# A change to a kernel

A Trainium2 kernel in raw Bass. Each change is traced through the code before it is run; then its result is given, and at the end why.

## The inputs

From the reference program:

~~~python
kernel_name = 'mk_early_fusion_d1_tok_img1024_r4_623484'
~~~

The reference program's inputs, by name, type and shape:

~~~text
x: float32 [64, 3, 96, 96]
txt: float32 [64, 32, 256]
L0_tok_W_lin: float32 [256, 768]
L0_tok_b_lin: float32 [256]
L0_tok_class_token: float32 [1, 1, 256]
L0_tok_position_embeddings: float32 [1, 37, 256]
L0_attn_w_qkv: float32 [256, 768]
L0_attn_w_out: float32 [256, 256]
L0_attn_b_out: float32 [256]
L0_ffn_norm1_w: float32 [256]
L0_ffn_Wq: float32 [256, 256]
L0_ffn_Wk: float32 [256, 64]
L0_ffn_Wv: float32 [256, 64]
L0_ffn_Wo: float32 [256, 256]
L0_ffn_norm2_w: float32 [256]
L0_ffn_router_w: float32 [256, 8]
L0_ffn_router_b: float32 [8]
L0_ffn_W1: float32 [8, 256, 1024]
L0_ffn_b1: float32 [8, 1024]
L0_ffn_W2: float32 [8, 256, 1024]
L0_ffn_b2: float32 [8, 1024]
L0_ffn_W3: float32 [8, 1024, 256]
L0_ffn_b3: float32 [8, 256]
~~~

## The kernel

This version passes the check below. Parts that the changes do not touch are left out, as marked.

~~~python
import numpy as np
import concourse.bass as bass
from concourse import mybir
from contextlib import ExitStack, contextmanager
F32 = mybir.dt.float32
BF16 = mybir.dt.bfloat16
U32 = mybir.dt.uint32
F32R = mybir.dt.float32r
ALU = mybir.AluOpType
ACT = mybir.ActivationFunctionType
AX = mybir.AxisListType
B = 64
D = 256
KC = D // 128
# ... lines 15 to 19 left out
SP_ = SEQ + 1
ROWS = B * SP_
NT = ROWS // 128
ET = (NPATCH + 2) // 2
NPAIR = (SEQ - 1) // 2
WT = NPAIR // 2
H = 16
HD = 16
G = 4
KV6 = 6
E = 8
FF = 1024
FC = FF // 128
WP = FC
W3P = 4
EARLY = 3
# ... lines 36 to 48 stand in the diff
        yield 2 * p + lo
def each_tile(eng, lo, hi, body):
    body(lo, lo % 2)
    body(lo + 1, (lo + 1) % 2)
    end = lo + 2 + (hi - lo - 2) // 2 * 2
    with pairs(eng, lo + 2, end) as i:
        body(i, lo % 2)
        body(i + 1, (lo + 1) % 2)
    if end < hi:
        body(hi - 1, (hi - 1) % 2)
class Chain:
    def __init__(self, eng, sem, per_tile):
        self.eng, self.sem, self.per_tile, self.n = eng, sem, per_tile, per_tile
    def tile(self, i):
        assert self.n == self.per_tile
        self.base, self.n = i * self.per_tile, 0
    def __call__(self, ins):
        ins.then_inc(self.sem, 1)
        self.n += 1
        assert self.n <= self.per_tile
        self.eng.wait_ge(self.sem, self.base + self.n)
# ... lines 70 to 85 left out
def program(nc, xp, emb, txt, w_lin, w_qkv, w_out, b_out, cnt, ident_h, mask_h, rope_h,
            n1w, wq, wk, wv, wo, n2w, rw, rb, w1, b1, w2, b2, w3, b3, route_h, expert_h, out):
    ctx = ExitStack()
    def dram(name, shape):
        return nc.dram_tensor(name, shape, F32).ap()
# ... lines 91 to 93 left out
    xs_d = dram("xs_d", [MT * R, XC])
# ... lines 95 to 100 left out
    with ctx:
        def sb(name, shape, dt=F32):
            return ctx.enter_context(nc.sbuf_tensor(name, shape, dt))
        def carve(region, *shape):
            n = int(np.prod(shape[1:]))
            ap = region[0][0:shape[0], region[1]:region[1] + n]
            region[1] += n
            assert region[1] <= region[0].shape[-1]
            if len(shape) == 2:
                return ap
            names = "abcd"[:len(shape) - 1]
            return ap.rearrange(f"p ({' '.join(names)}) -> p {' '.join(names)}", **dict(zip(names, shape[1:])))
        def sem(name):
            return ctx.enter_context(nc.semaphore(name))
        bank = [ctx.enter_context(nc.psum_tensor(f"bank{i}", [128, 512], F32)) for i in range(8)]
        @contextmanager
        def over():
            with ExitStack() as own:
                yield lambda name, shape, dt=F32: own.enter_context(nc.sbuf_tensor(name, shape, dt))
        with over() as own:
            w12 = [own(f"w12_{s}", [128, 2 * KC, FF])[:] for s in range(2)]
            w3s = [own(f"w3s{s}", [128, FC, D])[:] for s in range(2)]
        with over() as own:
            w12l = [own(f"w12l{s}", [128, 2 * KC, FF], F32R)[:] for s in range(2)]
            w3l = [own(f"w3l{s}", [128, FC, D], F32R)[:] for s in range(2)]
            w12h = [own(f"w12h{s}", [128, 2 * KC, FF], F32R)[:] for s in range(2)]
            w3h = [own(f"w3h{s}", [128, FC, D], F32R)[:] for s in range(2)]
# ... lines 128 to 133 stand in the diff
        wqkv_sb = sb("wqkv_sb", [128, KC, 3 * D])
        wout_sb = sb("wout_sb", [128, KC, D])
        bout_sb = sb("bout_sb", [1, D])
        cnt_sb = sb("cnt_sb", [1, 3, 128])
        rope_sb = sb("rope_sb", [128, 2, SP_])
        n1w_sb = sb("n1w_sb", [128, 2])
        rope_e = sb("rope_e", [128, 2, SP_])
        rope_o = sb("rope_o", [128, 2, SP_])
        wq_sb = sb("wq_sb", [128, KC, 4, 128])
        wk_sb = sb("wk_sb", [128, KC, 128])
        wv_sb = sb("wv_sb", [128, KC, G * HD])
        wo_sb = sb("wo_sb", [128, KC, D])
        n2w_sb = sb("n2w_sb", [128, D])
        rw_sb = sb("rw_sb", [128, KC, E])
        rb_sb = sb("rb_sb", [128, E])
        mask_f = sb("mask_f", [SP_, SP_])
        mask_b = sb("mask_b", [SP_, G, SP_], BF16)
        ident_b = sb("ident_b", [128, 128], BF16)
# ... lines 152 to 160 stand in the diff
        s_const = sem("s_const")
        s_setup = sem("s_setup")
        s_zero = sem("s_zero")
        s_zeroed = sem("s_zeroed")
        s_fill = sem("s_fill")
        ab = [mem, 0]
        h_sb = carve(ab, 128, NT, D)
        u_sb = carve(ab, 128, NT, D)
        region_b = [mem, ab[1]]
        xin = [carve(ab, 128, PC, 128) for s in range(2)]
        erow = [sb(f"erow{s}", [4, 128 + D]) for s in range(2)]
# ... lines 172 to 176 left out
        qkv = [carve(ab, 128, 3 * D) for s in range(2)]
# ... lines 178 to 183 left out
        kvw = [carve(ab, 128, KV6, 2 * D) for s in range(2)]
        qw = [carve(ab, 128, 2, D) for s in range(2)]
        prod = carve(ab, 128, 2 * KV6 * D)
# ... lines 187 to 192 left out
        ow = [carve(ab, 128, 2, D) for s in range(2)]
# ... lines 194 to 196 left out
        ac = [carve(region_b, 128, 2, D) for s in range(2)]
        resc = [carve(region_b, 128, D) for s in range(2)]
        oT = [carve(ab, 128, D) for s in range(2)]
        usl = [carve(ab, 128, 2, D) for s in range(2)]
        lst = [sb(f"lst{s}", [128, 6]) for s in range(2)]
        lmv = [sb(f"lmv{s}", [128, 2]) for s in range(2)]
        lr = [sb(f"lr{s}", [128, 6]) for s in range(2)]
        l_tr, l_oT, l_mm, l_h1, l_mv, l_rs, l_u = (
            sem(n) for n in ("l_tr", "l_oT", "l_mm", "l_h1", "l_mv", "l_rs", "l_u"))
        l_st = [sem(f"l_st{s}") for s in range(2)]
        l_ch, l_cp = sem("l_ch"), sem("l_cp")
        xg = [carve(region_b, SP_, 2, D) for s in range(2)]
# ... lines 209 to 216 stand in the diff
        pT = [carve(region_b, SP_, G, SP_) for s in range(2)]
        rec = carve(region_b, SP_, 4, G)
        og = [carve(region_b, SP_, 2, D) for s in range(2)]
        b_in = [sem(f"b_in{s}") for s in range(2)]
# ... lines 221 to 227 stand in the diff
        ssq = [carve(region_b, 128, 1) for s in range(2)]
        r3 = [carve(region_b, 128, 2) for s in range(2)]
        x2 = [carve(region_b, 128, D) for s in range(2)]
        x2T = [carve(region_b, 128, D) for s in range(2)]
        lg_all = sb("lg_all", [128, NT, E])
        topv_all = sb("topv_all", [128, NT, 2])
        topi_all = sb("topi_all", [128, NT, 2])
        c_in = [sem(f"c_in{s}") for s in range(2)]
        c_tr, c_aT, c_mm, c_h2, c_sq, c_rs, c_x2, c_res, c_xtr, c_x2T, c_rt, c_lg = (
            sem(n) for n in ("c_tr", "c_aT", "c_mm", "c_h2", "c_sq", "c_rs", "c_x2", "c_res", "c_xtr", "c_x2T", "c_rt",
# ... lines 238 to 243 stand in the diff
        tinc = sb("tinc", [128, NT, E])
        slotv = sb("slotv", [128, NT, E])
        cmp = sb("cmp", [128, E, 36])
        ntile = sb("ntile", [128, E])
        tend = sb("tend", [128, E])
        base_e = sb("base_e", [128, E])
        ecmp = sb("ecmp", [1, MT, E])
        eidx = sb("eidx", [1, MT])
        eidx_u = sb("eidx_u", [1, MT], U32)
        slot_f = sb("slot_f", [128, 2, NT])
        wts = sb("wts", [128, 2, NT])
# ... lines 255 to 257 left out
        xsc = [carve(region_b, 128, 2, 2 * XC) for s in range(2)]
# ... lines 259 to 262 left out
        b1s = [carve(region_m, 128, FC) for s in range(2)]
        b2s = [carve(region_m, 128, FC) for s in range(2)]
        b3s = [carve(region_m, 128, D) for s in range(2)]
        xm = [carve(region_m, 128, 2, XC) for s in range(2)]
        sil = [carve(region_m, 128, R) for s in range(2)]
        hT = [carve(region_m, 128, R) for s in range(2)]
        ym = [carve(region_m, 128, 2, D) for s in range(2)]
# ... lines 270 to 283 left out
        def need(eng, s, v):
            if not (isinstance(v, int) and v <= 0):
                eng.wait_ge(s, v)
# ... lines 287 to 293 left out
        CONSTS = [(wout_sb[:], w_out), (bout_sb[:], b_out), (cnt_sb[:], cnt), (rope_sb[:], rope_h),
                  (n1w_sb[:], n1w), (wq_sb[:], wq), (wk_sb[:], wk), (wv_sb[:], wv), (wo_sb[:], wo),
                  (n2w_sb[:], n2w.partition_broadcast(128)), (rw_sb[:], rw),
                  (rb_sb[:], rb.partition_broadcast(128)), (mask_f[:], mask_h), (route_f[:], route_h),
                  (expc[:], expert_h)]
        @block.sync
        def _(sp):
# ... lines 301 to 328 left out
            for dst, src in FIRST[:2]:
                sp.dma_start(dst, src).then_inc(s_first, 16)
# ... lines 331 to 338 left out
            for dst, src in CONSTS:
                sp.dma_start(dst, src).then_inc(s_const, 16)
# ... lines 341 to 352 left out
            def step(j, s, normed, patches):
# ... lines 354 to 368 left out
                if not isinstance(j, int) or 2 <= j < 2 + MT * R // 128 // ZR:
                    sp.dma_start(xs_d[bass.ds((j - 2) * ZR * 128, ZR * 128), :].rearrange("(p r) n -> p r n", p=128),
# ... lines 371 to 388 left out
            with pairs(sp, 2, NGRP) as g:
                b_step(g, 0)
                b_step(g + 1, 1)
            store_b(NGRP - 2, 0)
            store_b(NGRP - 1, 1)
            stored(sp, b_st, 0, NGRP)
# ... lines 395 to 420 left out
            def load_w12(j, s):
                ex = expert(j)
                for n, w in enumerate((w1, w2)):
                    sp.dma_start(w12[s][:, n * KC:(n + 1) * KC, :],
# ... lines 425 to 459 left out
        def _(pe):
            psE = [bank[0][:, 0:D], bank[1][:, 0:D]]
            psT = [bank[2][:, 0:D], bank[3][:, 0:D]]
            psQ = [(bank[4], bank[5]), (bank[6], bank[7])]
            pe.wait_ge(s_first, 16 * len(FIRST))
            def transposes(dst, src):
                for c in range(KC):
                    last = pe.transpose(dst[:, c * 128:(c + 1) * 128], src[:, c * 128:(c + 1) * 128], ident[:])
# ... lines 468 to 480 left out
            def project(i, s):
                pe.wait_ge(a_xnT, i + 1)
                need(pe, a_qkv, i - 1)
                for n, (lo, hi) in enumerate(((0, 512), (512, 768))):
                    for c in range(KC):
                        last = pe.matmul(psQ[s][n][:, 0:hi - lo], xnT[s][:, c * 128:(c + 1) * 128],
                                         wqkv_sb[:, c, lo:hi], start=(c == 0), stop=(c == KC - 1))
# ... lines 488 to 508 left out
            def l_part(j, s):
# ... lines 510 to 515 left out
                for q in range(2):
                    pe.wait_ge(l_oT, 2 * j + q + 1)
                    need(pe, l_h1, 2 * j + q - 1)
                    for c in range(KC):
# ... lines 520 to 530 left out
                    turn(2 * j + 6 + n, n)
                for n in range(normed):
                    project(2 * j + 6 + n, n)
                for n in range(patches):
                    embed(2 * j + 8 + n, n)
            steps(pe, step)
            l_part(WT - 1, 0)
            pe.wait_ge(l_h1, NT - 1)
            pe.wait_ge(a_qkv, NT)
            pe.wait_ge(s_setup, 1)
            psA, psB, psO, psP = bank[:4]
            psX = psA
# ... lines 543 to 549 stand in the diff
                        last = pe.transpose(psX[:, o:o + SP_], xg[s][:, m, par:D:2], ident[0:SP_, 0:SP_])
                last.then_inc(b_xt, 1)
            def qkv_b(g, s):
                pe.wait_ge(b_rope, g + 1)
                for i in range(4):
                    ps = (psA, psB)[i // 2]
                    for c in range(KC):
                        pe.matmul(ps[:, (i % 2) * 2 * SP_:(i % 2 + 1) * 2 * SP_], wq_sb[:, c, i, :], xr[:, c, :],
                                  start=(c == 0), stop=(c == KC - 1))
                for c in range(KC):
                    pe.matmul(psA[:, 4 * SP_:6 * SP_], wk_sb[:, c, :], xr[:, c, :],
                              start=(c == 0), stop=(c == KC - 1))
                for m in range(2):
                    for c in range(KC):
                        last = pe.matmul(psB[0:SP_, 4 * SP_ + m * 64:4 * SP_ + (m + 1) * 64],
                                         xr[:, c, m * SP_:(m + 1) * SP_], wv_sb[:, c, :],
                                         start=(c == 0), stop=(c == KC - 1))
                last.then_inc(b_qkv, 1)
            def scores(g, s, u):
# ... lines 569 to 580 stand in the diff
                pe.wait_ge(b_e, n + 1)
                need(pe, b_pt, n)
                for gr in range(G):
                    last = pe.transpose(psP[0:SP_, gr * SP_:(gr + 1) * SP_], p_sb[u % 4][:, gr, :],
                                        ident[0:SP_, 0:SP_])
                last.then_inc(b_t, 1)
            def values(g, s, u):
                n = 8 * g + u
                pe.wait_ge(b_pt, n + 1)
                if u % 4 == 0:
                    need(pe, b_on, 2 * g + u // 4)
                for gr in range(G):
                    o = (u % 4 * G + gr) * (HD + 1)
                    last = pe.matmul(psO[0:SP_, o:o + HD + 1], pT[u % 2][:, gr, :], v1[s][:, u // 4, gr, :],
# ... lines 595 to 601 left out
            def group(g, s, first=False, last=False):
                for u in range(U):
# ... lines 604 to 612 left out
                    if u == X_TURN and not last:
                        x_turn(g + 1, 1 - s)
                    if u == PROJECT and not last:
# ... lines 616 to 618 left out
            with pairs(pe, 2, NGRP - 2) as g:
                group(g, 0)
                group(g + 1, 1)
            group(NGRP - 2, 0)
            group(NGRP - 1, 1, last=True)
            values(NGRP - 1, 1, U - 1)
            pe.wait_ge(b_on, 2 * NGRP)
            psXT = [bank[4][:, 0:D], bank[5][:, 0:D]]
            psL = [bank[6][:, 0:E], bank[7][:, 0:E]]
# ... lines 628 to 632 left out
            def c_project(i, s):
                pe.wait_ge(c_aT, i + 1)
                need(pe, c_h2, i - 1)
                for c in range(KC):
                    last = pe.matmul(psE[s], aT[s][:, c * 128:(c + 1) * 128], wo_sb[:, c, :],
                                     start=(c == 0), stop=(c == KC - 1))
# ... lines 639 to 643 left out
            def c_route(i, s):
                pe.wait_ge(c_x2T, i + 1)
                need(pe, c_lg, i - 1)
                for c in range(KC):
                    last = pe.matmul(psL[s], x2T[s][:, c * 128:(c + 1) * 128], rw_sb[:, c, :],
                                     start=(c == 0), stop=(c == KC - 1))
# ... lines 650 to 682 left out
            pe.matmul(bank[0][:, 0:NT * E], tri_b[:], om, start=True, stop=True)
            pe.matmul(bank[1][:, 0:NT * E], ones_b[:], om, start=True, stop=True).then_inc(d_cnt, 1)
            pe.wait_ge(d_slot, 1)
            psM = [bank[0], bank[1]]
            psH = [bank[2 + k] for k in range(4)]
            psY = [bank[6], bank[7]]
            def m_turn(j, s):
                pe.wait_ge(m_x[s], ((j - s) // 2 + 1) * 16 if isinstance(j, int) else (j - s) * 8 + 16)
                need(pe, m_xT, j - 1)
                for c in range(KC):
# ... lines 693 to 696 left out
            def three(ps, wh, wl, xh, xl):
                parts = [(c, w, x) for c in range(len(wh)) for w, x in ((wh, xh), (wh, xl), (wl, xh))]
                for q, (c, w, x) in enumerate(parts):
                    last = pe.matmul(ps, w[c], x[c],
                                     start=(q == 0), stop=(q == len(parts) - 1))
                return last
            def m_up(j, s):
                pe.wait_ge(m_xT, j + 1)
                for k in range(FC):
                    pe.wait_ge(m_wlo, WP * j + k + 1)
                    need(pe, m_hT, FC * j + k - 3)
                    for n in range(2):
                        wh, wl = ([w[s][:, n * KC + c, k * 128:(k + 1) * 128] for c in range(KC)]
                                  for w in (w12h, w12l))
                        xh, xl = ([x[:, c * R:(c + 1) * R] for c in range(KC)] for x in (xmh, xml))
                        last = three(psH[k % 4][:, n * R:(n + 1) * R], wh, wl, xh, xl)
                    last.then_inc(m_h, 1)
            def m_down(j, s):
                need(pe, m_yo, j - 1)
                pe.wait_ge(m_w3lo, W3P * (j + 1))
                for m in range(2):
                    parts = [(k, h, w) for k in range(FC) for h, w in ((hTh, w3h[s]), (hTh, w3l[s]), (hTl, w3h[s]))]
                    for q, (k, h, w) in enumerate(parts):
# ... lines 720 to 729 left out
            each_tile(pe, 0, MT - 1, m_step)
# ... lines 731 to 733 left out
        def _(act):
            psT = [bank[2][:, 0:D], bank[3][:, 0:D]]
            psE = [bank[0][:, 0:D], bank[1][:, 0:D]]
            def h0_out(i, s):
                act.wait_ge(a_emb, i + 1)
                apart(act)
                rows = slice(0, B if isinstance(i, int) and i == ET - 1 else 128)
                act.copy(h_sb[rows, bass.ds(i, 1), :].rearrange("p o n -> p (o n)"), psE[s][rows, :])\
# ... lines 742 to 748 left out
            def l_norm(i, s, dst):
# ... lines 750 to 754 left out
                act.activation(dst, h, ACT.Identity, bias=lr[s][:, 5:6], scale=lr[s][:, 3:4]).then_inc(l_u, 1)
# ... lines 756 to 759 left out
            def a_turned(i, s):
                act.wait_ge(a_tr, i + 1)
                need(act, a_mm, i - 1)
                act.copy(xnT[s][:], psT[s]).then_inc(a_xnT, 1)
            def qkv_out(i, s):
                act.wait_ge(a_mm, i + 1)
                need(act, a_st[s], (i - s) * 16)
                act.copy(qkv[s][:, 0:512], bank[4 + 2 * s][:, :])
                act.copy(qkv[s][:, 512:768], bank[5 + 2 * s][:, 0:D]).then_inc(a_qkv, 1)
# ... lines 769 to 796 left out
            def l_turned(i, q):
                act.wait_ge(l_tr, i + 1)
                need(act, l_mm, i - 1)
                act.copy(oT[q][:], psT[q]).then_inc(l_oT, 1)
# ... lines 801 to 815 left out
                    qkv_out(2 * j + 6 + n, n)
                for n in range(patches):
                    h0_out(2 * j + 8 + n, n)
            steps(act, step)
            l_turned(2 * WT - 2, 0)
            l_turned(2 * WT - 1, 1)
            l_norms(WT - 1, 0)
            act.wait_ge(l_st[1], 32 * (WT // 2))
            l_norm(NT - 1, 0, usl[1][:, 0])
            psA, psB = bank[0], bank[1]
            psP = bank[3]
# ... lines 827 to 837 stand in the diff
            def b_exp(g, u):
                n = 8 * g + u
                act.wait_ge(b_p, n + 1)
                p = p_sb[u % 4][:].rearrange("p g k -> p (g k)")
                act.activation(p, p, ACT.Exp, scale=float(HD) ** -0.5).then_inc(b_e, 1)
            def b_pT(g, u):
                n = 8 * g + u
                act.wait_ge(b_t, n + 1)
                need(act, b_pv, n - 1)
                act.copy(pT[u % 2][:].rearrange("p g k -> p (g k)"), psP[0:SP_, 0:CW]).then_inc(b_pt, 1)
            def b_group(g, s, first=False, last=False):
                for u in range(U):
# ... lines 850 to 857 left out
                    if u == KEEP and not last:
# ... lines 859 to 864 left out
            with pairs(act, 2, NGRP - 2) as g:
                b_group(g, 0)
                b_group(g + 1, 1)
            b_group(NGRP - 2, 0)
            b_group(NGRP - 1, 1, last=True)
            b_pT(NGRP - 1, U - 1)
            psXT = [bank[4][:, 0:D], bank[5][:, 0:D]]
            def c_aTe(i, s):
                act.wait_ge(c_tr, i + 1)
                need(act, c_mm, i - 1)
                act.copy(aT[s][:], psT[s]).then_inc(c_aT, 1)
# ... lines 876 to 880 left out
            def c_x2Te(i, s):
                act.wait_ge(c_x2, i + 1)
                apart(act)
                act.copy(u_sb[:, bass.ds(i, 1), :].rearrange("p o n -> p (o n)"), x2[s][:])
                act.wait_ge(c_xtr, i + 1)
                need(act, c_rt, i - 1)
                act.copy(x2T[s][:], psXT[s]).then_inc(c_x2T, 1)
# ... lines 888 to 905 left out
            def s_tile(i, s, q):
                rows = xsc[s][:, q].rearrange("p (k n) -> p k n", k=2)
                act.copy(rows[:, :, 0:D], u_sb[:, bass.ds(i, 1), :].to_broadcast([128, 2, D]))
                act.copy(rows[:, :, D:XC], meta[:, bass.ds(i, 1), :, :].rearrange("p o k n -> p (o k) n"))
                for k in range(2):
                    last = act.copy(idx[s][q][k][:], slot_f[:, k, bass.ds(i, 1)])
# ... lines 912 to 917 left out
            each_tile(act, 0, WT, s_pair)
            act.wait_ge(s_out[1], 64 * (WT // 2))
            s_tile(NT - 1, 1, 0)
            psM = [bank[0], bank[1]]
            def m_silu(j, s, k):
# ... lines 923 to 926 left out
                act.activation(sil[k % 2][:], bank[2 + k % 4][:, 0:R], ACT.Silu, bias=b1s[s][:, k:k + 1])\
                   .then_inc(m_sil, 1)
            def m_hhigh(j, k):
# ... lines 930 to 932 left out
                act.copy(hTh[:, k, :], hT[k % 2]).then_inc(m_hh, 1)
            def m_in(j, s):
                act.wait_ge(m_tr, j + 1)
                act.copy(xmh, psM[s][:, :]).then_inc(m_xh, 1)
            def w12_high(j, s, p):
                if p == 0:
                    act.wait_ge(m_w12[s], (j - s) * 16 + 32)
                cols = slice(p * FF // WP, (p + 1) * FF // WP)
                act.copy(w12h[s][:, :, cols], w12[s][:, :, cols]).then_inc(m_whi, 1)
            def w3_high(j, s, p):
                if p == 0:
                    act.wait_ge(m_w3[s], (j - s) * 8 + 16)
                rows = slice(p * FC // W3P, (p + 1) * FC // W3P)
                act.copy(w3h[s][:, rows, :], w3s[s][:, rows, :]).then_inc(m_w3hi, 1)
# ... lines 947 to 971 left out
            each_tile(act, 0, MT - 1, m_tile)
# ... lines 973 to 975 left out
        def _(pool):
# ... lines 977 to 980 left out
            ca = Chain(pool, a_cp, 2)
            def a_scale(i, s):
# ... lines 983 to 986 left out
                ca(nc.gpsimd.tensor_scalar(r1[s][:, 0:1], mv[s][:, 1:2], 1e-5, None, ALU.add))
                ca(nc.gpsimd.tensor_tensor(r1[s][:, 1:2], r1[s][:, 0:1], half[:, 0:1], ALU.pow))
                apart(pool)
                nc.gpsimd.tensor_scalar(r1[s][:, 2:3], r1[s][:, 1:2], mv[s][:, 0:1], -1.0, ALU.mult, ALU.mult)\
# ... lines 991 to 993 left out
            cl = Chain(pool, l_cp, 2)
            def l_scale(i, s):
# ... lines 996 to 999 left out
                nc.gpsimd.tensor_scalar(lr[s][:, 0:1], lmv[s][:, 1:2], 1e-5, None, ALU.add)
                cl(nc.gpsimd.tensor_scalar(lr[s][:, 1:2], lmv[s][:, 1:2], 1.0 + 1e-6, 1e-11, ALU.mult, ALU.add))
                cl(nc.gpsimd.tensor_tensor(lr[s][:, 2:4], lr[s][:, 0:2], half[:], ALU.pow))
                apart(pool)
                nc.gpsimd.tensor_scalar(lr[s][:, 4:6], lr[s][:, 2:4], lmv[s][:, 0:1], -1.0, ALU.mult, ALU.mult)\
                  .then_inc(l_rs, 1)
            cw = Chain(pool, w_cp, 2)
            def w_weights(j):
# ... lines 1008 to 1012 left out
                cw(g.tensor_tensor(smax[:], erec[:], expc[:, edge:edge + 2].unsqueeze(2).to_broadcast([128, 2, 32]),
                                   ALU.mult))
                cw(g.tensor_tensor(ew[:], ew[:], smax[:].unsqueeze(3).to_broadcast([128, 2, 32, 4]), ALU.mult))
                apart(pool)
                g.tensor_copy(w6[:, :, 0:2], ew[:, 0, :, 0:2])
                g.tensor_copy(w6[:, :, 4:6], ew[:, 1, :, 2:4])
                g.tensor_tensor(w6[:, :, 2:4], ew[:, 0, :, 2:4], ew[:, 1, :, 0:2], ALU.add).then_inc(w_wt, 1)
            def step(j, s, normed, patches):
                if isinstance(j, int) and j == 0:
                    pool.wait_ge(s_const, 16 * len(CONSTS))
                    nc.gpsimd.tensor_copy(zero[:, :, XC - 1], expc[:, pad_rows:pad_rows + ZR]).then_inc(s_fill, 1)
                for n in range(normed):
                    a_scale(2 * j + 6 + n, n)
                w_weights(j)
                if not (isinstance(j, int) and j < 1):
                    l_scale(2 * j - 2, 0)
                    l_scale(2 * j - 1, 1)
# ... lines 1030 to 1035 stand in the diff
                pool.wait_ge(c_sq, i + 1)
                need(pool, c_x2, i - 1)
                apart(pool)
                cc(nc.gpsimd.tensor_scalar(r3[s][:, 0:1], ssq[s][:], 1.0 / D, 1e-6, ALU.mult, ALU.add))
                nc.gpsimd.tensor_tensor(r3[s][:, 1:2], r3[s][:, 0:1], half[:, 0:1], ALU.pow).then_inc(c_rs, 1)
                need(pool, c_st[s], (i - s) * 8)
                apart(pool)
                nc.gpsimd.tensor_tensor(resc[s][:].unsqueeze(1), h2c[s][:].unsqueeze(1), h_sb[:, bass.ds(i, 1), :],
                                        ALU.add).then_inc(c_res, 1)
            each_tile(pool, 0, NT, c_tile)
            pool.wait_ge(d_slot, 1)
            pool.wait_ge(s_zeroed, 16 * (MT * R // 128 // ZR + 2))
            def s_tile(i, s, q):
                pool.wait_ge(s_row, i + 1)
                apart(pool)
                for k in range(2):
                    nc.gpsimd.indirect_dma_start(
                        out=xs_d[:, :], out_offset=bass.IndirectOffsetOnAxis(ap=idx[s][q][k][:], axis=0),
                        in_=xsc[s][:, q, k * XC:(k + 1) * XC], in_offset=None).then_inc(s_out[s], 16)
# ... lines 1055 to 1057 left out
            each_tile(pool, 0, WT, s_pair)
            s_tile(NT - 1, 1, 0)
            stored(pool, c_st, 0, NT)
            def m_rows(j, s):
# ... lines 1062 to 1065 left out
                for m in range(2):
                    nc.gpsimd.tensor_copy(idm[s][m][:], xm[s][:, m, XC - 1:XC])
                nc.gpsimd.tensor_copy(wm[s][:], xm[s][:, :, D]).then_inc(m_meta, 1)
            def m_add(j, s):
# ... lines 1070 to 1073 left out
                for m in range(2):
                    nc.gpsimd.indirect_dma_start(
                        out=out_f[:, :], out_offset=bass.IndirectOffsetOnAxis(ap=idm[s][m][:], axis=0),
                        in_=ym[s][:, m], in_offset=None, compute_op=ALU.add).then_inc(o_st[s], 16)
# ... lines 1078 to 1081 left out
            each_tile(pool, 0, MT - 1, m_step)
            m_add(MT - 1, 1)
        @block.vector
        def _(dve):
            v = nc.vector
            psE = [bank[0][:, 0:D], bank[1][:, 0:D]]
            ca = Chain(dve, a_ch, 1)
# ... lines 1089 to 1101 left out
            cl = Chain(dve, l_ch, 1)
# ... lines 1103 to 1108 left out
            def l_add(i, s):
# ... lines 1110 to 1112 left out
                v.tensor_tensor(h, psE[s].unsqueeze(1), h, ALU.add).then_inc(l_h1, 1)
# ... lines 1114 to 1116 left out
            cw = Chain(dve, w_ch, 6)
            def w_tile(j, s, l_adds, stats):
# ... lines 1119 to 1122 left out
                cw(v.tensor_tensor(pv, qw[s].unsqueeze(2).to_broadcast([128, 2, KV6, D]),
                                   kk.unsqueeze(1).to_broadcast([128, 2, KV6, D]), ALU.mult))
                cw(v.tensor_reduce(sc[:].rearrange("p q h k -> p q k h"),
                                   prod.rearrange("p (q k h d) -> p q k h d", q=2, k=KV6, h=H), AX.X, ALU.add))
                win = bass.AP(sc[:].tensor, sc[:].offset, [list(sc[:].ap[0]), [2, 2], [KV6, 32], [1, 4]])
                cw(v.tensor_reduce(smax[:], win, AX.X, ALU.max))
                v.tensor_tensor(ew[:], win, smax[:].unsqueeze(3).to_broadcast([128, 2, 32, 4]), ALU.subtract)\
# ... lines 1130 to 1132 left out
                cw(v.tensor_reduce(esum[:], ew[:], AX.X, ALU.add))
# ... lines 1134 to 1138 left out
                for q in range(2):
                    pq = prod[:, q * KV6 * D:(q + 1) * KV6 * D].rearrange("p (h d k) -> p h d k", h=H, d=HD)
                    vv = kvw[s][:, :, D:2 * D].rearrange("p k (h d) -> p h d k", h=H)
                    wv_ = w6[:, q * H:(q + 1) * H, :].unsqueeze(2).to_broadcast([128, H, HD, KV6])
                    last = v.tensor_tensor(pq, vv, wv_, ALU.mult)
                cw(last)
                v.tensor_reduce(ow[s][:].rearrange("p q n -> p (q n)"),
                                prod.rearrange("p (n k) -> p n k", k=KV6), AX.X, ALU.add).then_inc(w_o, 1)
# ... lines 1147 to 1152 left out
                        l_add(2 * j - 1, 1)
                def stats():
                    if isinstance(j, int) and j == 6:
                        dve.wait_ge(a_txt, 32)
                    for n in range(normed):
                        i = 2 * j + 6 + n
                        a_stats(i, n, i < ET if isinstance(j, int) else patches > 0)
                w_tile(j, s, l_adds, stats)
            steps(dve, step)
            l_add(2 * WT - 2, 0)
            l_add(2 * WT - 1, 1)
            cl.tile(NT - 1)
# ... lines 1165 to 1172 stand in the diff
            v.tensor_copy(tri_b[:], route_f[:, 0:128])
            v.tensor_copy(ones_b[:], route_f[:, 128:256])
            for n in range(2):
                v.tensor_scalar(rope_e[:, n, :], rope_sb[:, n, :], n1w_sb[:, 0:1], None, ALU.mult)
            v.tensor_scalar(rope_o[:, 0, :], rope_sb[:, 1, :], n1w_sb[:, 1:2], -1.0, ALU.mult, ALU.mult)
# ... lines 1178 to 1196 stand in the diff
                dve.wait_ge(b_s, 8 * g + u + 1)
                v.tensor_reduce(pmax[u % 4][:], scores(u), AX.X, ALU.max).then_inc(b_mx, 1)
            def b_sub(g, u):
                n = 8 * g + u
                dve.wait_ge(b_mx, n + 1)
                need(dve, b_t, n - 3)
                v.tensor_tensor(p_sb[u % 4][:], scores(u), pmax[u % 4][:].unsqueeze(2).to_broadcast([SP_, G, SP_]),
                                ALU.subtract).then_inc(b_p, 1)
            def b_norm(g, s, m):
                dve.wait_ge(b_pv, 8 * g + 4 * m + 4)
                if m == 0:
                    need(dve, b_st[s], (g - s) * 8)
                o4 = psO[0:SP_, 0:4 * G * (HD + 1)].rearrange("p (i g d) -> p i g d", i=4, g=G)
                v.reciprocal(rec[:], o4[:, :, :, HD]).then_inc(b_rc, 1)
                dve.wait_ge(b_rc, 2 * g + m + 1)
                dst = og[s][:, m, :].rearrange("p (g i d) -> p i g d", g=G, i=4)
# ... lines 1213 to 1218 stand in the diff
                    if u < U - 1:
                        b_max(g, u + 1)
                    elif not last:
                        b_max(g + 1, 0)
                    b_sub(g, u)
                    if u == 6:
                        b_norm(g, s, 0)
                    if u == 2 and not first:
# ... lines 1227 to 1232 stand in the diff
                b_group(g, 0)
                b_group(g + 1, 1)
            b_group(NGRP - 2, 0)
            b_group(NGRP - 1, 1, last=True)
            b_norm(NGRP - 1, 1, 1)
            psL = [bank[6][:, 0:E], bank[7][:, 0:E]]
            def c_h(i, s):
                dve.wait_ge(c_mm, i + 1)
                need(dve, c_res, i - 1)
                need(dve, c_x2, i - 1)
                v.tensor_tensor(h2c[s][:].unsqueeze(1), psE[s].unsqueeze(1), u_sb[:, bass.ds(i, 1), :], ALU.add)\
                 .then_inc(c_h2, 1)
            def c_norm(i, s):
# ... lines 1246 to 1248 left out
                v.scalar_tensor_tensor(x2[s][:], h2c[s][:], r3[s][:, 1:2], n2w_sb[:], ALU.mult, ALU.mult)\
                 .then_inc(c_x2, 1)
            def c_logits(i, s):
                dve.wait_ge(c_rt, i + 1)
                v.tensor_tensor(lg_all[:, bass.ds(i, 1), :], psL[s].unsqueeze(1), rb_sb[:].unsqueeze(1), ALU.add)\
# ... lines 1254 to 1260 left out
            each_tile(dve, 1, NT, c_step)
# ... lines 1262 to 1264 left out
            cd = Chain(dve, d_ch, 64)
# ... lines 1266 to 1268 left out
            reverse = expc[:, rev:rev + E].unsqueeze(1).to_broadcast(per_expert)
            for k in range(2):
                cd(v.tensor_reduce(topv_all[:, :, k], lg_all[:], AX.X, ALU.max))
                cd(v.tensor_tensor(slotv[:], lg_all[:], topv_all[:, :, k].unsqueeze(2).to_broadcast(per_expert),
                                   ALU.is_equal))
                cd(v.tensor_tensor(slotv[:], slotv[:], reverse, ALU.mult))
                cd(v.tensor_reduce(topi_all[:, :, k], slotv[:], AX.X, ALU.max))
                cd(v.tensor_tensor(oh[:, k], reverse, topi_all[:, :, k].unsqueeze(2).to_broadcast(per_expert),
                                   ALU.is_equal))
                if k == 0:
                    cd(v.scalar_tensor_tensor(lg_all[:], oh[:, 0], -3.0e38, lg_all[:], ALU.mult, ALU.add))
            v.tensor_tensor(om_b[:], oh[:, 0], oh[:, 1], ALU.add).then_inc(d_oh, 1)
            v.tensor_tensor(tdiff[:], topv_all[:, :, 1], topv_all[:, :, 0], ALU.subtract).then_inc(d_w, 1)
            dve.wait_ge(d_w, 2)
            cd(v.tensor_scalar(wts[:, 1], tdiff[:], 1.0, None, ALU.add))
            cd(v.reciprocal(wts[:, 0], wts[:, 1]))
            cd(v.tensor_tensor(wts[:, 1], wts[:, 0], tdiff[:], ALU.mult))
            dve.wait_ge(d_cnt, 1)
            cd(v.tensor_copy(tcnt[:], bank[1][:, 0:NT * E].rearrange("p (t e) -> p t e", e=E)))
            for e in range(E):
                cd(v.tensor_tensor_scan(tinc[:, :, e], route_f[:, 128:128 + NT], tcnt[:, :, e], 0.0, ALU.mult, ALU.add))
            cd(v.tensor_tensor(cmp[:], tinc[:, NT - 1, :].unsqueeze(2).to_broadcast([128, E, 36]),
                               expc[:, E:E + 36].unsqueeze(1).to_broadcast([128, E, 36]), ALU.is_gt))
            cd(v.tensor_reduce(ntile[:], cmp[:], AX.X, ALU.add))
            cd(v.tensor_tensor_scan(tend[:], route_f[:, 128:128 + E], ntile[:], 0.0, ALU.mult, ALU.add))
            cd(v.tensor_tensor(base_e[:], tend[:], ntile[:], ALU.subtract))
            cd(v.tensor_scalar(base_e[:], base_e[:], float(R), None, ALU.mult))
            cd(v.tensor_tensor(ecmp[:], expc[0:1, E + 36:E + 36 + MT].unsqueeze(2).to_broadcast([1, MT, E]),
                               tend[0:1, :].unsqueeze(1).to_broadcast([1, MT, E]), ALU.is_ge))
            cd(v.tensor_reduce(eidx[:], ecmp[:], AX.X, ALU.add))
            v.tensor_scalar(eidx_u[:], eidx[:], float(E - 1), None, ALU.min).then_inc(d_exp, 1)
            cd(v.tensor_tensor(slotv[:], bank[0][:, 0:NT * E].rearrange("p (t e) -> p t e", e=E), tinc[:], ALU.add))
            cd(v.tensor_tensor(slotv[:], slotv[:], tcnt[:], ALU.subtract))
            cd(v.tensor_tensor(slotv[:], slotv[:], base_e[:].unsqueeze(1).to_broadcast([128, NT, E]), ALU.add))
            for k in range(2):
                cd(v.tensor_tensor(oh[:, k], oh[:, k], slotv[:], ALU.mult))
                cd(v.tensor_reduce(slot_f[:, k], oh[:, k], AX.X, ALU.add))
            for k in range(2):
                cd(v.tensor_copy(meta[:, :, k, 0], wts[:, k]))
                cd(v.tensor_copy(meta[:, :, k, 1], expc[:, row_numbers:row_numbers + NT]))
            dve.sem_inc(d_slot, 1)
            psM = [bank[0], bank[1]]
            def rest(dst, whole, high):
                return v.tensor_tensor(dst, whole, high.bitcast(F32), ALU.subtract)
# ... lines 1313 to 1323 left out
            def m_hidden(j, s, k):
                dve.wait_ge(m_sil, FC * j + k + 1)
                need(dve, m_hl, FC * j + k - 1)
                v.scalar_tensor_tensor(hT[k % 2], bank[2 + k % 4][:, R:2 * R], b2s[s][:, k:k + 1],
                                       sil[k % 2][:], ALU.add, ALU.mult).then_inc(m_hT, 1)
# ... lines 1329 to 1331 left out
            def m_yout(j, s):
# ... lines 1333 to 1335 left out
                v.tensor_tensor(ym[s][:], bank[6 + s][:, :].rearrange("p (m n) -> p m n", m=2),
                                b3s[s][:].unsqueeze(1).to_broadcast([128, 2, D]), ALU.add).then_inc(m_yo, 1)
# ... lines 1338 to 1356 left out
            each_tile(dve, 0, MT - 1, m_tile)
            m_tile(MT - 1, 1, last=True)
            m_yout(MT - 1, 1)
def kernel(**inputs):
    import concourse.bacc as _bacc
    from concourse.bass_utils import run_bass_kernel_spmd as _run
    f = np.float32
    g = {k: np.asarray(v) for k, v in inputs.items()}
    def order(tiles):
        return [4 * (i // 2) + i % 2 + 2 * h if i < NT - 1 else i * 2 + h for i in range(tiles) for h in range(2)]
    x = g["x"].reshape(B, 3, 6, 16, 6, 16).transpose(2, 4, 1, 3, 5, 0).reshape(NPATCH, PATCH, B)
    xp = np.zeros((2 * ET + 2, PATCH, B), f)
    xp[1:1 + NPATCH] = x
    xp = xp[order(ET)].reshape(ET, 2, PC, 128, B).transpose(0, 3, 2, 1, 4).reshape(ET, 128, PC, 128)
    sel = np.zeros((ET, 4, 2, B), f)
# ... lines 1372 to 1375 left out
    pos = np.zeros((2 * ET + 2, D), f)
    pos[:1 + NPATCH] = g["L0_tok_position_embeddings"][0]
    rows = np.zeros((ET, 4, D), f)
    rows[:, 0:2] = pos[order(ET)].reshape(ET, 2, D)
    rows[:, 2] = g["L0_tok_b_lin"]
    rows[:, 3] = g["L0_tok_class_token"][0, 0]
    emb = np.concatenate([sel.reshape(ET, 4, 128), rows], 2)
    tx = np.zeros((SP_, B, D), f)
    tx[1 + NPATCH:SEQ] = g["txt"].transpose(1, 0, 2)
    tx = tx[order(NT)[2 * (ET - 1):]].reshape(NT - ET + 1, 128, D).transpose(1, 0, 2)
    def chunks(w):
        return np.ascontiguousarray(w.reshape(-1, 128, w.shape[-1]).transpose(1, 0, 2))
    cnt = np.full((1, 3, 2, B), 2.0, f)
    cnt[:, 0, 0] = cnt[:, 2, 1] = 1.0
    theta = (f(1.0) / np.power(f(10000.0), np.arange(128, dtype=f) / f(128))).astype(f)
# ... lines 1391 to 1406 stand in the diff
    arrays = [
        ("xp", xp), ("emb", emb), ("txt", tx),
        ("w_lin", chunks(g["L0_tok_W_lin"].T)), ("w_qkv", chunks(g["L0_attn_w_qkv"])),
        ("w_out", chunks(g["L0_attn_w_out"])), ("b_out", g["L0_attn_b_out"].reshape(1, D)),
        ("cnt", cnt.reshape(1, 3, 128)), ("ident_h", np.eye(128, dtype=f)),
        ("mask_h", np.triu(np.full((SP_, SP_), MASK, f), k=1)), ("rope_h", rope),
        ("n1w", np.ascontiguousarray(g["L0_ffn_norm1_w"].reshape(128, 2))),
        ("wq", wq.reshape(128, KC, 4, 128)), ("wk", wk.reshape(128, KC, 128)),
        ("wv", chunks(g["L0_ffn_Wv"])), ("wo", chunks(g["L0_ffn_Wo"])), ("n2w", g["L0_ffn_norm2_w"]),
        ("rw", chunks(g["L0_ffn_router_w"])), ("rb", g["L0_ffn_router_b"]),
        ("w1", g["L0_ffn_W1"]), ("b1", np.ascontiguousarray(g["L0_ffn_b1"].reshape(E, FC, 128).transpose(0, 2, 1))),
        ("w2", g["L0_ffn_W2"]), ("b2", np.ascontiguousarray(g["L0_ffn_b2"].reshape(E, FC, 128).transpose(0, 2, 1))),
        ("w3", g["L0_ffn_W3"]), ("b3", g["L0_ffn_b3"]),
        ("route_h", np.concatenate([np.triu(np.ones((128, 128), f), k=1), np.ones((128, 128), f)], 1)),
        ("expert_h", consts),
# ... lines 1422 to 1424 left out
    for name, a in arrays:
        a = np.ascontiguousarray(a)
        feeds[f"in_{name}"] = a
        args.append(nc.dram_tensor(f"in_{name}", a.shape, mybir.dt.from_np(a.dtype), kind="ExternalInput").ap())
# ... lines 1429 to 1431 left out
    rows = r.results[0]["out_rows"][:ROWS].reshape(SP_, B, D)
    return np.ascontiguousarray(rows[np.argsort(order(NT))][:SEQ].transpose(1, 0, 2))
~~~

## The check

Each version is built for the chip and then run in the instruction-level simulator with its race detector on. The run must end, and the outputs must be finite and agree with the reference within bounds. A version can fail by a data race, a semaphore race, a deadlock, NaN or inf, wrong values, a read of memory that it has not written, or a refusal by the build. The simulator fills memory that was never written with NaN and refuses most reads of bytes that still belong to an earlier tile.

## Change 1, to the kernel above

~~~diff
--- before.py
+++ after.py
@@ -36,13 +36,14 @@
 R = 256
 MT = (2 * ROWS + E * (R - 1)) // R
 NGRP = B // 2
-X_TURN, ROTATE, PROJECT, KEEP = 0, 2, 2, 3
+X_TURN, ROTATE, PROJECT, KEEP, LOWS = 0, 2, 2, 3, 4
 U = 8
 CW = G * SP_
 MASK = -1.0e9
 ZR = 7
 XC = D + 2
 PAD = 128 * ZR
+BELOW = 28704
 @contextmanager
 def pairs(eng, lo, hi):
     with eng.Fori(0, (hi - lo) // 2) as p:
@@ -128,6 +129,12 @@
             xmh, xml = (own(f"xm{n}", [128, KC * R], F32R)[:] for n in "hl")
             hTh, hTl = (own(f"hT{n}", [128, FC, R], F32R)[:] for n in "hl")
             m_cols = 4 * 3 * KC * FF + 2 * KC * R + 2 * FC * R
+        with over() as own:
+            own("below", [128, BELOW])
+            qh = own("qh", [128, 4, 2 * SP_], F32R)
+            qs = [own(f"qs{s}", [128, 4, 2 * SP_], F32R) for s in range(2)]
+            kbh = [own(f"kbh{s}", [128, 2, G, SP_], F32R) for s in range(2)]
+            kbl = [own(f"kbl{s}", [128, 2, G, SP_], F32R) for s in range(2)]
         mem = sb("mem", [128, 34880])
         ident = sb("ident", [128, 128])
         wl_sb = sb("wl_sb", [128, PC, D])
@@ -152,9 +159,10 @@
         route_f = sb("route_f", [128, 256])
         tri_b = sb("tri_b", [128, 128], BF16)
         ones_b = sb("ones_b", [128, 128], BF16)
-        expc = sb("expc", [128, E + 36 + 48 + 6 + E + ZR + NT])
+        expc = sb("expc", [128, E + 36 + 48 + 6 + E + ZR + NT + 1])
         rev = E + 36 + 48 + 6
         pad_rows, row_numbers = rev + E, rev + E + ZR
+        lows = row_numbers + NT
         zero = sb("zero", [128, ZR, XC])
         half = sb("half", [128, 2])
         s_first = sem("s_first")
@@ -209,8 +217,6 @@
         ra = carve(region_b, 128, 2, 2 * SP_)
         rb_ = carve(region_b, 128, 2, 2 * SP_)
         xr = carve(region_b, 128, KC, 2 * SP_)
-        qT = [carve(region_b, 128, 4, 2 * SP_) for s in range(2)]
-        kbd = [carve(region_b, 128, 2, G, SP_) for s in range(2)]
         v1 = [carve(region_b, SP_, 2, G, HD + 1) for s in range(2)]
         pmax = [carve(region_b, SP_, G) for s in range(4)]
         p_sb = [carve(region_b, SP_, G, SP_) for s in range(4)]
@@ -221,7 +227,8 @@
         b_xt, b_rope, b_qkv, b_qe, b_s, b_p, b_e, b_t, b_pt, b_pv, b_on = (
             sem(n) for n in ("b_xt", "b_rope", "b_qkv", "b_qe", "b_s", "b_p", "b_e", "b_t", "b_pt", "b_pv", "b_on"))
         b_st = [sem(f"b_st{s}") for s in range(2)]
-        b_ch, b_mx, b_rc = sem("b_ch"), sem("b_mx"), sem("b_rc")
+        b_mx, b_rc = sem("b_mx"), sem("b_rc")
+        b_xs, b_ql = sem("b_xs"), sem("b_ql")
         aT = [carve(region_b, 128, D) for s in range(2)]
         h2c = [carve(region_b, 128, D) for s in range(2)]
         sq = carve(region_b, 128, D)
@@ -238,6 +245,7 @@
                              "c_lg"))
         c_st = [sem(f"c_st{s}") for s in range(2)]
         c_ch, c_cp = sem("c_ch"), sem("c_cp")
+        assert region_b[1] + 4 * 2 * XC <= BELOW
         oh = sb("oh", [128, 2, NT, E])
         om_b = sb("om_b", [128, NT, E], BF16)
         tcnt = sb("tcnt", [128, NT, E])
@@ -543,7 +551,8 @@
             psS = bank[4:]
             def x_turn(g, s):
                 pe.wait_ge(b_in[s], ((g - s) // 2 + 1) * 16 if isinstance(g, int) else (g - s) * 8 + 16)
-                need(pe, b_qe, 2 * g)
+                need(pe, b_qe, g)
+                need(pe, b_ql, g)
                 for par in range(2):
                     for m in range(2):
                         o = par * 2 * SP_ + m * SP_
@@ -569,12 +578,16 @@
                 n = 8 * g + u
                 m, i = u // 4, u % 4
                 if u == 0:
-                    pe.wait_ge(b_qe, 2 * g + 2)
+                    pe.wait_ge(b_qe, g + 1)
+                    pe.wait_ge(b_ql, g + 1)
                 need(pe, b_p, n - 3)
                 ps = psS[u % 4][0:SP_, 0:CW]
                 pe.matmul(ps, ident_b[0:SP_, 0:SP_], mask_b[:].rearrange("p g k -> p (g k)"),
                           start=True, stop=False, skip_group_check=True)
-                pe.matmul(ps, qT[s][:, i, m * SP_:(m + 1) * SP_], kbd[s][:, m].rearrange("p g k -> p (g k)"),
+                q = qs[s][:, i, m * SP_:(m + 1) * SP_]
+                pe.matmul(ps, q, kbh[s][:, m].rearrange("p g k -> p (g k)"),
+                          start=False, stop=False, skip_group_check=True)
+                pe.matmul(ps, q, kbl[s][:, m].rearrange("p g k -> p (g k)"),
                           start=False, stop=True, skip_group_check=True).then_inc(b_s, 1)
             def p_turn(g, u):
                 n = 8 * g + u
@@ -827,11 +840,12 @@
             def b_evac(g, s):
                 act.wait_ge(b_qkv, g + 1)
                 need(act, b_pv, U * (g - 1))
-                act.copy(qT[s][:, 0:2, :].rearrange("p i t -> p (i t)"), psA[:, 0:4 * SP_])
+                need(act, b_ql, g)
+                act.copy(qh[:, 0:2, :].rearrange("p i t -> p (i t)"), psA[:, 0:4 * SP_])
                 for gr in range(G):
                     rows = slice(32 * gr, 32 * gr + 32)
-                    act.copy(kbd[s][rows, :, gr, :], psA[rows, 4 * SP_:6 * SP_].rearrange("p (m t) -> p m t", m=2))
-                act.copy(qT[s][:, 2:4, :].rearrange("p i t -> p (i t)"), psB[:, 0:4 * SP_]).then_inc(b_qe, 1)
+                    act.copy(kbh[s][rows, :, gr, :], psA[rows, 4 * SP_:6 * SP_].rearrange("p (m t) -> p m t", m=2))
+                act.copy(qh[:, 2:4, :].rearrange("p i t -> p (i t)"), psB[:, 0:4 * SP_])
                 act.copy(v1[s][:, :, :, 0:HD],
                          psB[0:SP_, 4 * SP_:4 * SP_ + 2 * G * HD].rearrange("p (m g d) -> p m g d", m=2, g=G))\
                    .then_inc(b_qe, 1)
@@ -1030,6 +1044,11 @@
             steps(pool, step)
             for i in range(NT - 3, NT):
                 l_scale(i, i % 2)
+            def b_join(g, s):
+                pool.wait_ge(b_xs, 2 * g + 2)
+                need(pool, b_qkv, g)
+                nc.gpsimd.tensor_tensor(xr[:], ra[:], rb_[:], ALU.add).then_inc(b_rope, 1)
+            each_tile(pool, 0, NGRP, b_join)
             cc = Chain(pool, c_cp, 1)
             def c_tile(i, s):
                 cc.tile(i)
@@ -1165,8 +1184,9 @@
             l_stats(NT - 1, 0)
             v.memset(v1[0][:], 1.0)
             v.memset(v1[1][:], 1.0)
-            v.memset(kbd[0][:], 0.0)
-            v.memset(kbd[1][:], 0.0)
+            for s in range(2):
+                v.memset(kbh[s][:].bitcast(F32), 0.0)
+                v.memset(kbl[s][:].bitcast(F32), 0.0)
             for g in range(G):
                 v.tensor_copy(mask_b[:, g, :], mask_f[:])
             v.tensor_copy(ident_b[:], ident[:])
@@ -1178,19 +1198,28 @@
             v.tensor_scalar(rope_o[:, 1, :], rope_sb[:, 0, :], n1w_sb[:, 1:2], None, ALU.mult)
             dve.drain().then_inc(s_setup, 1)
             dve.wait_ge(s_setup, 1)
-            psX, psO, psS = bank[0], bank[2], bank[4:]
-            cr = Chain(dve, b_ch, 2)
+            psX, psA, psB, psO, psS = bank[0], bank[0], bank[1], bank[2], bank[4:]
             def b_rotate(g, s):
-                cr.tile(g)
                 dve.wait_ge(b_xt, g + 1)
+                need(dve, b_rope, g)
                 shape = [128, 2, 2, SP_]
                 for n, (dst, tab) in enumerate(((ra, rope_e), (rb_, rope_o))):
                     src = psX[:, n * 2 * SP_:(n + 1) * 2 * SP_].rearrange("p (m t) -> p m t", m=2)
-                    cr(v.tensor_tensor(dst[:].rearrange("p c (m t) -> p c m t", m=2),
-                                       src.unsqueeze(1).to_broadcast(shape),
-                                       tab[:].unsqueeze(2).to_broadcast(shape), ALU.mult))
-                need(dve, b_qkv, g)
-                v.tensor_tensor(xr[:], ra[:], rb_[:], ALU.add).then_inc(b_rope, 1)
+                    v.tensor_tensor(dst[:].rearrange("p c (m t) -> p c m t", m=2),
+                                    src.unsqueeze(1).to_broadcast(shape),
+                                    tab[:].unsqueeze(2).to_broadcast(shape), ALU.mult).then_inc(b_xs, 1)
+            def b_low(g, s):
+                dve.wait_ge(b_qe, g + 1)
+                for n, ps in enumerate((psA, psB)):
+                    v.scalar_tensor_tensor(qs[s][:, 2 * n:2 * n + 2, :].rearrange("p i t -> p (i t)"),
+                                           qh[:, 2 * n:2 * n + 2, :].rearrange("p i t -> p (i t)").bitcast(F32),
+                                           expc[:, lows:lows + 1], ps[:, 0:4 * SP_], ALU.mult, ALU.add)
+                for gr in range(G):
+                    rows = slice(32 * gr, 32 * gr + 32)
+                    last = v.tensor_tensor(kbl[s][rows, :, gr, :],
+                                           psA[rows, 4 * SP_:6 * SP_].rearrange("p (m t) -> p m t", m=2),
+                                           kbh[s][rows, :, gr, :].bitcast(F32), ALU.subtract)
+                last.then_inc(b_ql, 1)
             def scores(u):
                 return psS[u % 4][0:SP_, 0:CW].rearrange("p (g k) -> p g k", g=G)
             def b_max(g, u):
@@ -1213,6 +1242,7 @@
                 v.tensor_tensor(dst, o4[:, :, :, 0:HD], rec[:].unsqueeze(3).to_broadcast([SP_, 4, G, HD]),
                                 ALU.mult).then_inc(b_on, 1)
             b_rotate(0, 0)
+            b_low(0, 0)
             b_max(0, 0)
             def b_group(g, s, first=False, last=False):
                 for u in range(U):
@@ -1227,6 +1257,8 @@
                         b_norm(g - 1, 1 - s, 1)
                     if u == ROTATE and not last:
                         b_rotate(g + 1, 1 - s)
+                    if u == LOWS and not last:
+                        b_low(g + 1, 1 - s)
             b_group(0, 0, first=True)
             b_group(1, 1)
             with pairs(dve, 2, NGRP - 2) as g:
@@ -1391,16 +1423,17 @@
     ang = theta[:, None] * np.arange(SP_, dtype=f)[None]
     rope = np.stack([np.cos(ang), np.sin(ang)], 1).astype(f)
     wq = np.zeros((128, KC, 4, G, 32), f)
-    wq[..., :HD] = g["L0_ffn_Wq"].reshape(KC, 128, G, 4, HD).transpose(1, 0, 3, 2, 4)
+    wq[..., :HD] = wq[..., HD:] = g["L0_ffn_Wq"].reshape(KC, 128, G, 4, HD).transpose(1, 0, 3, 2, 4)
     wk = np.zeros((128, KC, G, 32), f)
-    wk[..., :HD] = g["L0_ffn_Wk"].reshape(KC, 128, G, HD).transpose(1, 0, 2, 3)
-    consts = np.zeros((128, E + 36 + 48 + 6 + E + ZR + NT), f)
+    wk[..., :HD] = wk[..., HD:] = g["L0_ffn_Wk"].reshape(KC, 128, G, HD).transpose(1, 0, 2, 3)
+    consts = np.zeros((128, E + 36 + 48 + 6 + E + ZR + NT + 1), f)
     consts[:, :E] = np.arange(E)
     consts[:, E:E + 36] = R * np.arange(36)
     consts[:, E + 36:E + 84] = np.arange(48)
     consts[:, E + 90:2 * E + 90] = E - np.arange(E)
     consts[:, 2 * E + 90:2 * E + 90 + ZR] = ROWS + np.arange(PAD).reshape(128, ZR)
-    consts[:, 2 * E + 90 + ZR:] = np.arange(128)[:, None] + 128 * np.arange(NT)
+    consts[:, 2 * E + 90 + ZR:-1] = np.arange(128)[:, None] + 128 * np.arange(NT)
+    consts[:, -1] = np.where(np.arange(128) % 32 < HD, 0.0, -1.0)
     consts[:, E + 84:E + 90] = 1.0
     consts[:B, E + 84] = 0.0
     consts[B:, E + 89] = 0.0
~~~

### Trace

1. Hunks in order.
 - Constants: adds `LOWS = 4` and `BELOW = 28704`.
 - `over()` block: `below`, then F32R `qh`, `qs[2]`, `kbh[2]`, `kbl[2]`, aliasing `mem`.
 - `expc` gets one more column, `lows`.
 - `region_b` loses `qT` and `kbd`.
 - `b_ch` goes; `b_xs` and `b_ql` come; an assert on `region_b` is added.
 - PE: `x_turn` waits `b_qe` g and `b_ql` g. `scores` waits both at g+1 and runs two F32R matmuls after the mask matmul (banks 4-7).
 - ACT `b_evac`: writes `qh`, `kbh`, `v1`, with one `b_qe` increment, and waits `b_ql`.
 - Pool `b_join`: forms `xr` and increments `b_rope`.
 - DVE: memsets of `kbh`/`kbl`; `b_rotate` without the chain; new `b_low` before the first `b_max` and at u == 4.
 - Host: `wq`, `wk` duplicated into rows HD..31; `consts[:, -1]` is 0 or -1.

2. Sizes. `expc` slices `E:E+36`, the 48 tile numbers and ZR = 7 agree with a text length of 32. Then SEQ = 69, SP_ = 70, NT = 35, and MT = (8960+2040)//256 = 42, which makes 2*MT/7 = 12 whole and MT even, as the loops need. `psA` uses 6*70 = 420 columns and `psB` 280+128 = 408; both fit a bank.

3. Does the assert hold? `region_b` begins at 2*35*256 = 17920. `ac` 1024 and `resc` 512 give 19456; `xg` 20480; `ra`, `rb_`, `xr` 21320; `v1` 21592; `pmax` 21608; `p_sb` 22728; `pT` 23288; `rec` 23304; `og` 24328; `aT`, `h2c`, `sq` 25608; `ssq`, `r3` 25614; `x2`, `x2T` 26638. Adding 4*2*258 = 2064 gives 28702 <= 28704. `xsc` ends there too, just below `qh`.

4. Where do the new tensors land? `qh` is 560 words, `qs` 1120, `kbh` 1120, `kbl` 1120: 28704 to 32624, inside `mem`'s 34880. `over()` frees its space before `mem` is allocated, so the base is shared. The passing kernel uses this for `w12`/`w12l`. SBUF use grows by one `expc` column; the full total cannot be formed.

5. Which earlier data lies at 28704..32624? The `ab` carves printed sum to 15872, ending at 33792 plus at most 1088 unseen words. `usl` therefore starts at 32768 or above and is clear. `prod`, perhaps `ow` and part of `oT` can overlap. The kbh/kbl memsets follow `l_add(2 * WT - 1, 1)`. That needs the tile's projection by PE, which follows `l_oT`, the transposes of `ow`, and hence the last reduce of `prod`. The wait line of `l_add` is omitted, but it reads `psE[s]` from that projection. ACT's first `qh` write is behind `b_qkv`, which is behind PE's `s_setup` wait, after `dve.drain()`.

6. Does the moved `v1` memset, 21320..21592, hit a live buffer? Depending on omitted carves it is `qkv[1]` or `kvw[0]`. Stores from `qkv` have to land before SP loads the last window of K/V rows, and DVE consumed those windows earlier. The exact SP waits are left out; nothing printed leaves this open.

7. Among the later users of the same bytes: the m-phase carves begin at `m_cols` = 29696 if `region_m` starts there, so `b1s`, `b2s`, `b3s` alias `qs`. Their loads belong to expert-indexed tiles, known only after `d_exp`, long after the last scores.

8. Rotation. `b_rotate(g)` waits `b_xt` g+1 and `b_rope` g, so Pool has read the previous `ra`/`rb_`. Each product increments `b_xs`: 2 for g = 0, 4 for g = 1, 64 at g = 31. Pool waits `2 * g + 2` and `b_qkv` g, so PE finished with the old `xr`. `each_tile(pool, 0, NGRP, ...)` makes 32 joins and DVE makes 32 rotations. Pool touches SBUF only. The removed chain waited for the products before the add on DVE; `b_xs` now does that.

9. Bank 0. PE's qkv matmuls into `psA` follow `b_rope`, hence both reads of `psX`. ACT evacuates after `b_qkv`. DVE `b_low` starts after `b_qe` g+1, whose only increment sits on ACT's last copy; the Trainium skill's PSUM page makes ScalarE's queue strict FIFO and engine-attached updates fire on completion. Can PE overwrite under `b_low`? `x_turn(g+1)` waits `b_ql` g+1, which closes it. Bank 1 is rewritten only after the next `b_rope`, and DVE's next rotation is behind `b_low`. ACT and DVE never hold these banks together: ACT's next evacuation waits `b_qkv`.

10. Slot reuse. `qh` is single: `need(act, b_ql, g)` covers it. `qs[s]`, `kbl[s]`, `kbh[s]` of group g replace those of g-2: `b_evac` waits `b_pv` 8(g-1), so group g-2's values, and their scores, are over; `b_low` inherits this through `b_qe`.

11. Hang? At the start: `x_turn(0)`, `b_rotate(0)`, join, project, evacuate, `b_low(0)`, scores, `b_max(0,0)`. In a middle group: PE turns at u=0, DVE rotates at 2, PE projects at 2, ACT keeps at 3, DVE lows at 4. DVE blocked at u=4 has already issued `b_sub(g,4)`, so ACT's exponent 4 has its input. `scores(g,5)`, needed just before, wants only `b_p` 8g+2. `scores(g+1,0)` waits `b_ql`, and its place is in omitted lines; with four score banks the `b_p` n-3 wait makes n's predecessor four back, so it should not precede PE's u=2 projection. Last group: `not last` skips `b_low`; total 32.

12. Arithmetic. Rows 0-15 of each 32: 0*qh + q, rounded to F32R, is the high part. Rows 16-31: -qh + q is the low part. `kbh` and `kbl` hold high and low k in all 32 rows. The products sum to (qhigh+qlow)(khigh+klow), once each. Off-diagonal blocks are zero from the memsets. The column index `lows` = row_numbers + NT = 148 matches `consts[:, -1]`, and `...:-1` leaves exactly 35 row numbers.

13. Operand rules. `scalar_tensor_tensor` has one PSUM tensor (`ps`), one SBUF tensor and an SBUF scalar, all at partition 0. The Trainium skill's PSUM page allows a VectorE instruction one PSUM tensor input. The `kbl` subtraction has one PSUM and one SBUF input, same start quadrant. Matmul operands are both F32R, moving 280, stationary 70. Does the F32-bitcast memset of an F32R operand offend a rounding check of the builder? The Trainium skill does not say; zeros need no rounding, and every other writer outputs F32R.

14. Weighing. The riskiest new access is DVE's read of banks 0 and 1 in `b_low`, closed against ACT by its wait for `b_qe` g+1 and against PE by `need(pe, b_ql, g)` in `x_turn`. The aliasing over old `ab` buffers is closed by `l_add` and `s_setup`. Residual doubt: the bitcast memset and omitted lines. The forecast is that the version passes.

Verdict before the run: it passes the check (chance of passing: 82 in 100).

### Result

The version passed the check. It also gave the right result on a Trainium2 chip.

## Why change 1 passed

A near version failed with a data race:

~~~text
PsumBankConflict: PSUM bank conflict (core 0): DVE READ(bank1) and the earlier Activation READ(bank1) both use PSUM bank 1, partitions 0-31, and nothing orders them: the earlier instruction is Activation instruction #287 and engine DVE is only synchronized with Activation instructions through #286.
Prior Instruction I-4869 : ACT TensorCopy out=[dt.float32@mem_set+21320:[[34880, 70], [17, 8], [1, 16]]] in=[dt.float32@bank1_set+280:[[512, 70], [1, 128]]]  update:S[b_qe]++1
[cut]
~~~

From that version to this one:

~~~diff
--- before.py
+++ after.py
@@ -229,5 +229,5 @@
         b_st = [sem(f"b_st{s}") for s in range(2)]
         b_mx, b_rc = sem("b_mx"), sem("b_rc")
-        b_qh, b_xs, b_ql = sem("b_qh"), sem("b_xs"), sem("b_ql")
+        b_xs, b_ql = sem("b_xs"), sem("b_ql")
         aT = [carve(region_b, 128, D) for s in range(2)]
         h2c = [carve(region_b, 128, D) for s in range(2)]
@@ -846,5 +846,5 @@
                     rows = slice(32 * gr, 32 * gr + 32)
                     act.copy(kbh[s][rows, :, gr, :], psA[rows, 4 * SP_:6 * SP_].rearrange("p (m t) -> p m t", m=2))
-                act.copy(qh[:, 2:4, :].rearrange("p i t -> p (i t)"), psB[:, 0:4 * SP_]).then_inc(b_qh, 1)
+                act.copy(qh[:, 2:4, :].rearrange("p i t -> p (i t)"), psB[:, 0:4 * SP_])
                 act.copy(v1[s][:, :, :, 0:HD],
                          psB[0:SP_, 4 * SP_:4 * SP_ + 2 * G * HD].rearrange("p (m g d) -> p m g d", m=2, g=G))\
@@ -1210,5 +1210,5 @@
                                     tab[:].unsqueeze(2).to_broadcast(shape), ALU.mult).then_inc(b_xs, 1)
             def b_low(g, s):
-                dve.wait_ge(b_qh, g + 1)
+                dve.wait_ge(b_qe, g + 1)
                 for n, ps in enumerate((psA, psB)):
                     v.scalar_tensor_tensor(qs[s][:, 2 * n:2 * n + 2, :].rearrange("p i t -> p (i t)"),
~~~

The weakest place is DVE's extra read of banks 0 and 1 in `b_low`, because ACT's `b_evac` reads the same banks. `dve.wait_ge(b_qe, g + 1)` keeps the engines apart: the only `b_qe` increment sits on the `v1` copy, ACT's last read of `psB`, and ScalarE's queue is strict FIFO.

The near version released `b_low` one instruction earlier, through `b_qh` on the `qh[:, 2:4, :]` copy. The following `v1` copy was not covered. The message names it: `bank1_set+280` read by 70 partitions into `mem_set+21320`, `update:S[b_qe]++1`. It is #287, while DVE is synchronized only through #286. The DVE side is a bank 1 read, likely the `psB` pass of `b_low`.

Both accesses are reads, and their columns differ (0 to 279 against 280 to 407). The deciding rule is in the Trainium skill's PSUM page and in the message: two engines in one bank and quadrant conflict, reads included. That page reports such read pairs raising the chip error; the near version on a chip is not run.

At the other end, `need(pe, b_ql, g)` in `x_turn` stops PE from overwriting bank 0 under `b_low`. Bank 1 is rewritten only after the next `b_rope`, which needs a rotation that DVE issues after `b_low`.

The trace in hindsight. The forecast was right. Step 9 decided it: `b_low` starts after a `b_qe` increment that "sits on ACT's last copy", exactly what the near version lacked. The recount agrees: the carves end at 28702, the new tensors at 32624, `lows` is 148. Step 11 placed `scores(g+1,0)` after the projection by a guess; `b_p` n-3 alone does not give that order, and the lines are left out. Steps 5 and 6 leaned on omitted waits of `l_add` and SP. The pass settles that the build accepts the F32-bitcast memset of step 13 and that the run does not hang.

To carry over. When a second engine is given a read of PSUM banks that another engine is evacuating, check that its wait counts the last instruction touching each bank, not merely the one producing the operand; reads at other columns of the bank still conflict.
